# A change to a kernel

A Trainium2 kernel in Tile. Each change is traced through the code before it is run; then its result is given, and at the end why.

## The inputs

From the reference program:

~~~python
kernel_name = 'mk_adj_preln_d2_adj_64_8a1050'
~~~

The reference program's inputs, by name, type and shape:

~~~text
x: float32 [4096, 64]
adj: float32 [4096, 4096]
L0_gnn_weight: float32 [64, 64]
L0_gnn_bias: float32 [64]
L1_gnn_weight: float32 [64, 64]
L1_gnn_bias: float32 [64]
~~~

## The kernel

This version passes the check below. Parts that the changes do not touch are left out, as marked.

~~~python
import math
from contextlib import ExitStack
import numpy as np
import concourse.bass as bass
import concourse.tile as tile
from concourse import mybir
from concourse.masks import make_identity, make_lower_triangular
from concourse._compat import with_exitstack
F32 = mybir.dt.float32
BF16 = mybir.dt.bfloat16
F8 = mybir.dt.float8e4
AF = mybir.ActivationFunctionType
ALU = mybir.AluOpType
AX = mybir.AxisListType
PSUM = bass.MemoryType.PSUM
P = 128
# ... lines 17 to 28 left out
LN2 = math.log(2.0)
BIG = 128.0
W_SHIFT = 26
I32 = mybir.dt.int32
F8W = mybir.dt.float8e5
I16 = mybir.dt.int16
U8 = mybir.dt.uint8
# ... lines 36 to 53 stand in the diff
TANH_C = [-1 / 3, 2 / 15, -17 / 315, 62 / 2835, -1382 / 155925, 21844 / 6081075]
TANH_TOP = 20.0
@with_exitstack
def dense_path(
    ctx: ExitStack,
    tc: tile.TileContext,
    x: bass.AP,
    adj: bass.AP,
    w0: bass.AP,
    b0: bass.AP,
# ... lines 64 to 66 left out
):
    nc = tc.nc
    N, D = x.shape
    NB = N // P
    SB = 4
    SW = SB * P
    NS = NB // SB
    DA = D + 2
    x_v = x.rearrange("(b p) c -> p b c", p=P)
    out_v = out.rearrange("(b p) c -> p b c", p=P)
    const = ctx.enter_context(tc.tile_pool(name="const", bufs=1))
    maskp = ctx.enter_context(tc.tile_pool(name="mask", bufs=1))
    vp = ctx.enter_context(tc.tile_pool(name="vp", bufs=1, space=bass.MemoryType.DRAM))
# ... lines 80 to 100 left out
    nc.scalar.dma_start(out=b0_sb, in_=b0.partition_broadcast(P))
    b1_sb = const.tile([P, D], F32, name="b1_sb")
    nc.scalar.dma_start(out=b1_sb, in_=b1.partition_broadcast(P))
    def cols(t, n=D):
        return t.unsqueeze(2).to_broadcast([t.shape[0], t.shape[1], n])
    def layernorm_relu(pool, xin, h, sq):
# ... lines 107 to 110 left out
        nc.vector.tensor_reduce(mean, xin, AX.X, ALU.add)
        nc.vector.tensor_scalar(mean, mean, 1.0 / D, None, ALU.mult)
        nc.vector.tensor_tensor(h, xin, cols(mean), ALU.subtract)
        nc.scalar.activation(sq, h, AF.Square)
        nc.vector.tensor_reduce(ve, sq, AX.X, ALU.add)
# ... lines 116 to 122 left out
        nc.vector.scalar_tensor_tensor(h, h, 0.0, cols(r), ALU.max, ALU.mult)
    masks = [maskp.tile([P, NB, SW], F8, name=f"mask{s}") for s in range(NS)]
    v_dram = vp.tile([N, D], F32, name="v_dram")
    with ExitStack() as l0:
        keep = l0.enter_context(tc.tile_pool(name="keep", bufs=1))
# ... lines 128 to 131 left out
        rb = keep.tile([P, NB], F32, name="rb")
# ... lines 133 to 135 left out
        with tc.tile_pool(name="prep", bufs=1) as prep, tc.tile_pool(
            name="prep_ps", bufs=2, space=PSUM
        ) as pps:
# ... lines 139 to 144 left out
            nc.scalar.activation(sq, h, AF.Square)
            nc.vector.tensor_reduce(x2, sq, AX.X, ALU.add)
# ... lines 147 to 155 left out
            nc.vector.tensor_tensor(hb[:, :, 0:D], h, cols(rb), ALU.mult)
            nc.vector.tensor_tensor(hb[:, :, D : D + 1], x2.unsqueeze(2), rb.unsqueeze(2), ALU.mult)
            nc.vector.tensor_copy(hb[:, :, D + 1 : D + 2], rb.unsqueeze(2))
            nc.vector.memset(hb[:, :, DA : DA + 1], 0.0)
            for g in range(NS):
                tp = pps.tile([P, SW], F32, name="tp")
                for k in range(SB):
                    nc.tensor.transpose(tp[0:DA, bass.ts(k, P)], hb[:, g * SB + k, 0:DA], ident)
                nc.scalar.copy(lhs[:, bass.ts(g, SW)], tp[0:DA, :])
        adjp = l0.enter_context(tc.tile_pool(name="adjp", bufs=4))
        work = l0.enter_context(tc.tile_pool(name="work", bufs=4))
# ... lines 167 to 169 left out
        fin = l0.enter_context(tc.tile_pool(name="fin", bufs=1))
# ... lines 171 to 173 left out
        ps_m = l0.enter_context(tc.tile_pool(name="ps_m", bufs=2, space=PSUM))
        def group(s):
            hb2 = fin.tile([P, SB, DA], F32, name="hb2")
            blk = hb[:, bass.ts(s, SB), :]
# ... lines 178 to 180 left out
            tp = ps_m.tile([P, SW], F32, name="mi")
# ... lines 182 to 185 left out
            sp = ps_m.tile([P, SW], F32, name="mi")
# ... lines 187 to 198 left out
        def load(s, j):
            a_sb = adjp.tile([P, SB, P], F32, name="a_sb")
# ... lines 201 to 235 left out
        def transpose(t):
            a_ps = ps_a.tile([P, SW], BF16, name="a_ps")
            upper = t["a"].bitcast(BF16)
            for k in range(SB):
                nc.tensor.transpose(a_ps[:, bass.ts(k, P)], upper[:, k, 1 : 2 * P : 2], ident_b)
            nc.scalar.activation(masks[t["s"]][:, t["j"], :], a_ps, AF.Copy, saturate=False)
        def aggregate(t):
            s, j, r = t["s"], t["j"], t["r"]
            at = masks[s][:, j, :]
# ... lines 245 to 248 left out
        def finish(s, gr):
            bs = bass.ts(s, SB)
            gs = fin.tile([DA + 1, SW], F32, name="gs")
            nc.scalar.copy(gs, gr["g"][0 : DA + 1, :])
            gp = ps_m.tile([P, SW], F32, name="mi")
# ... lines 254 to 280 left out
            tp = ps_m.tile([P, SW], F32, name="mi")
            for k in range(SB):
                nc.tensor.transpose(tp[0:D, bass.ts(k, P)], tmp[:, k, :], ident)
            at = fin.tile([DA + 1, SW], F32, name="gs")
            nc.scalar.copy(at[0:D, :], tp[0:D, :])
            tr = ps_m.tile([P, SW], F32, name="mi")
# ... lines 287 to 326 left out
    l1 = ctx.enter_context(tc.tile_pool(name="l1", bufs=1))
    x1 = l1.tile([P, NB, D], F32, name="x1")
    sup = l1.tile([P, NB, 2 * D], BF16, name="sup")
# ... lines 330 to 333 left out
    before = l1.tile([P, P], BF16, name="before")
# ... lines 335 to 343 left out
    with tc.tile_pool(name="mid", bufs=1) as mid, tc.tile_pool(name="mid2", bufs=2) as mid2, tc.tile_pool(
        name="mid_ps", bufs=2, space=PSUM
    ) as mps:
# ... lines 347 to 366 left out
        nc.vector.tensor_tensor(sq, v_all, cols(th), ALU.mult)
        nc.vector.tensor_tensor(x1, x1, sq, ALU.add)
        layernorm_relu(mid, x1, h, sq)
        for g in range(NS):
            bs = bass.ts(g, SB)
            tp = mps.tile([P, SW], F32, name="tp1")
            for k in range(SB):
                nc.tensor.transpose(tp[0:D, bass.ts(k, P)], h[:, g * SB + k, :], ident)
            ht = mid2.tile([D, SW], F32, name="ht")
            nc.scalar.copy(ht, tp[0:D, :])
            sp = mps.tile([P, SB, D], F32, name="sp1")
            for k in range(SB):
                nc.tensor.matmul(
                    sp[:, k, :], lhsT=ht[:, bass.ts(k, P)], rhs=w1_sb, start=True, stop=True
# ... lines 381 to 383 left out
            parts = [sup[:, bs, 0:D], sup[:, bs, D : 2 * D], sup3[:, bs, :]]
            for n, part in enumerate(parts):
                nc.vector.tensor_copy(part, res)
                if n < 2:
                    nc.vector.tensor_tensor(res, res, part, ALU.subtract)
        nc.vector.tensor_tensor(x1, x1, b1_sb.unsqueeze(1).to_broadcast([P, NB, D]), ALU.add)
    wk = ctx.enter_context(tc.tile_pool(name="wk", bufs=8))
    fk = ctx.enter_context(tc.tile_pool(name="fk", bufs=2))
    def write(s, o_ps, pool):
        bs = bass.ts(s, SB)
        ot = fk.tile([P, SW], F32, name="ot")
        nc.scalar.mul(ot, o_ps, 2.0**W_SHIFT)
        rp = pool.tile([P, SW], F32, name=f"t{s % 4}")
# ... lines 397 to 402 left out
        nc.vector.tensor_tensor(o_sb, rpv, x1[:, bs, :], ALU.add)
        nc.sync.dma_start(out=out_v[:, bs, :], in_=o_sb)
    for half in range(2):
        with tc.tile_pool(name=f"ps_t{half}", bufs=1, space=PSUM) as ps_t, tc.tile_pool(
            name=f"ps_o{half}", bufs=1, space=PSUM
        ) as ps_o:
            groups = range(half * 4, half * 4 + 4)
            t_ps = {s: ps_t.tile([P, SW], F32, name=f"t{s % 4}") for s in groups}
            o_ps = {s: ps_o.tile([P, SW], F32, name=f"o{s % 4}") for s in groups}
            def gather(j, ws):
                for s, w in ws.items():
                    nc.tensor.matmul(
                        o_ps[s], lhsT=sup[:, j, :], rhs=w, start=(j == NB - 1), stop=(j == 0)
# ... lines 416 to 425 left out
            with tc.manual_schedule():
                prev = None
                for j in reversed(range(NB)):
# ... lines 429 to 437 left out
                    if prev is not None:
                        gather(*prev)
                    ws = {}
                    for s in groups:
                        ws[s] = wk.tile([P, SW], BF16, name="w")
# ... lines 443 to 458 left out
def kernel_body(
# ... lines 460 to 464 left out
    b0: bass.AP,
# ... lines 466 to 468 left out
):
    nc = tc.nc
    N, D = x.shape
    NB = N // P
    NQ = NB // QB
    QR = QB * P
    DT = D + 1
    NS = NB // RUN
# ... lines 477 to 483 stand in the diff
    out_v = out.rearrange("(s p l) c -> p s l c", p=P, l=RUN)
# ... lines 485 to 490 stand in the diff
    flag_d = dram.tile([1, 1], I32, name="flag_d")
    def by_rows(t):
        return t.rearrange("(p b) c -> p b c", p=P)
    with ExitStack() as fast:
        fast.enter_context(tc.block(name="lists", schedule_with_timeline_sim=True))
        const = fast.enter_context(tc.tile_pool(name="const", bufs=1))
        maskp = fast.enter_context(tc.tile_pool(name="mask", bufs=1))
# ... lines 498 to 511 left out
        nc.scalar.dma_start(out=b0_sb, in_=b0.partition_broadcast(P))
# ... lines 513 to 518 left out
        before = const.tile([P, P], BF16, name="before")
# ... lines 520 to 547 left out
        full = const.tile([P, NQ, 6], F32, name="full")
        nc.vector.memset(full, 0.0)
        bv = const.tile([P, NB], F32, name="bv")
        kap = const.tile([P, NB], F32, name="kap")
        srb = const.tile([P, NB], F32, name="srb")
        deg = const.tile([P, NB], F32, name="deg")
        ell_v = const.tile([P, NB, ELL], F32, name="ell_v")
# ... lines 555 to 562 stand in the diff
            nb = xin.shape[1]
            mean = pool.tile([P, nb], F32, name="ln_mean")
            ve = pool.tile([P, nb], F32, name="ln_ve")
            r = pool.tile([P, nb], F32, name="ln_r")
            t = pool.tile([P, nb], F32, name="ln_t")
            nc.vector.tensor_reduce(mean, xin, AX.X, ALU.add)
            nc.vector.tensor_scalar(mean, mean, 1.0 / D, None, ALU.mult)
            nc.vector.tensor_tensor(h, xin, cols(mean), ALU.subtract)
            nc.scalar.activation(sq, h, AF.Square)
            nc.vector.tensor_reduce(ve, sq, AX.X, ALU.add)
# ... lines 573 to 579 left out
            nc.vector.scalar_tensor_tensor(h, h, 0.0, cols(r), ALU.max, ALU.mult)
        def tanh_over(pool, s):
# ... lines 582 to 601 left out
            nc.vector.scalar_tensor_tensor(p, p, 1.0, n, ALU.add, ALU.subtract)
# ... lines 603 to 605 left out
        masks = [maskp.tile([P, NB, QR], F8W, name=f"mask{q}") for q in range(NQ)]
        words16 = [m.bitcast(I16) for m in masks]
        adjp = fast.enter_context(tc.tile_pool(name="adjp", bufs=3))
        lst = fast.enter_context(tc.tile_pool(name="lst", bufs=1))
        late2 = masks[NQ - 2].bitcast(F32).rearrange("p b c -> p (b c)")[:, 16 * QR // 4 :]
# ... lines 611 to 625 left out
        nc.vector.tensor_scalar(
            final, ident[:, P - 1 : P].to_broadcast([P, P]), 2.0 ** (W8_SHIFT + 1), None, ALU.mult
        )
        late = masks[NQ - 1].bitcast(F32).rearrange("p b c -> p (b c)")
        def part(at, n):
            return late[:, at : at + NB * n].rearrange("p (b c) -> p b c", c=n)
        xin = part(0, D)
        nc.sync.dma_start(out=xin.rearrange("p (s l) c -> p s l c", l=RUN), in_=x_v)
        tab = part(NB * D, DT)
        sq = part(NB * (D + DT), D)
        h = tab[:, :, 1:DT]
        class spare:
            at = NB * (2 * D + DT)
            @classmethod
            def tile(cls, shape, dt, name):
                cls.at += shape[1]
                return late[:, cls.at - shape[1] : cls.at]
        x2, ab, sg = (spare.tile([P, NB], F32, name=n) for n in ("x2", "ab", "sg"))
        layernorm_relu(spare, xin, h, sq)
        nc.scalar.activation(sq, h, AF.Square)
        nc.vector.tensor_reduce(x2, sq, AX.X, ALU.add)
# ... lines 647 to 652 left out
        nc.vector.scalar_tensor_tensor(srb, sg, -1.0, ab, ALU.add, ALU.mult)
        nc.vector.tensor_copy(tab[:, :, 0], srb)
        nc.sync.dma_start(out=by_rows(tab_d), in_=tab)
        hp = masks[NQ - 2].bitcast(BF16).rearrange("p b c -> p (b c)")[:, 0 : NB * 3 * DT]
        hp = hp.rearrange("p (b n c) -> p b n c", n=3, c=DT)
        for n in range(3):
            nc.vector.tensor_copy(hp[:, :, n, :], tab)
# ... lines 660 to 666 stand in the diff
        mid = fast.enter_context(tc.tile_pool(name="mid", bufs=1))
        tbp = fast.enter_context(tc.tile_pool(name="tbp", bufs=2))
        ps_a = fast.enter_context(tc.tile_pool(name="ps_a", bufs=2, space=PSUM))
        ps_w = fast.enter_context(tc.tile_pool(name="ps_w", bufs=1, space=PSUM))
        ps_t = fast.enter_context(tc.tile_pool(name="ps_t", bufs=1, space=PSUM))
        ps_o = fast.enter_context(tc.tile_pool(name="ps_o", bufs=1, space=PSUM))
        ps_s = fast.enter_context(tc.tile_pool(name="ps_s", bufs=1, space=PSUM))
        ps_m = fast.enter_context(tc.tile_pool(name="ps_m", bufs=1, space=PSUM))
# ... lines 675 to 681 stand in the diff
            upper = a_sb.bitcast(BF16)[:, 1 : 2 * UC : 2].rearrange("p (f l) -> p l f", l=RUN)
            a_ps = ps_a.tile([P, RUN, P], BF16, name="a_ps")
            for l in range(RUN):
                nc.tensor.transpose(a_ps[:, l, :], upper[:, l, :], ident_b)
            q, b = divmod(rb, QB)
            nc.scalar.activation(
# ... lines 688 to 693 left out
        def pack(rb, n):
            q, b = divmod(rb, QB)
            if n == 0 and rb % 2 == 0:
                st["words", rb // 2] = ps_w.tile([P, 2, NG], F32, name="words")
                nc.tensor.matmul(
                    st["words", rb // 2].rearrange("p k g -> p (k g)"),
                    lhsT=ones_r,
                    rhs=gn.unsqueeze(1).to_broadcast([1, 2, NG]),
# ... lines 702 to 704 left out
            words = st["words", rb // 2]
# ... lines 706 to 714 left out
        def fetch_words(rb):
            st["wsb", rb // 2] = lst.tile([P, 2, NG], F32, name="wsb")
            nc.scalar.copy(st["wsb", rb // 2], st["words", rb // 2])
        def search(rb):
            q, b = divmod(rb, QB)
            if b == 0:
                st["cand", q] = lst.tile([P, QB, CAND], F32, name="cand")
            src = st["wsb", rb // 2][:, rb % 2, :]
            for r in range(CAND // 8):
                top = st["cand", q][:, b, r * 8 : r * 8 + 8]
                nc.vector.max(out=top, in_=src)
                if r < CAND // 8 - 1:
                    nc.vector.match_replace(
                        out=src, in_to_replace=top, in_values=src, imm_value=0.0
                    )
        def ell_lists(rb, nb):
            q, b = divmod(rb, QB)
            w = st["cand", q][:, b : b + nb, 0:ELL]
            r2 = slice(rb, rb + nb)
            ci = lst.tile([P, 4, ELL], I32, name="ci4")[:, 0:nb]
            e = lst.tile([P, 4, ELL], I32, name="e4")[:, 0:nb]
            kk = lst.tile([P, 4, ELL], F32, name="kk4")[:, 0:nb]
            t = lst.tile([P, 4, ELL], F32, name="t4")[:, 0:nb]
# ... lines 738 to 742 left out
            nc.vector.scalar_tensor_tensor(ell_v[:, r2], kk, 0.0, t, ALU.is_ge, ALU.mult)
            nc.vector.tensor_scalar(ell_i[:, r2], ell_v[:, r2], -1.0, 0.0, ALU.add, ALU.max)
        def tail_split(q):
            cand = st["cand", q]
            fl = full[:, q, :]
            bs = bass.ts(q, QB)
            nc.vector.tensor_reduce(fl[:, 0:1], cand[:, :, CAND - 1], AX.X, ALU.max)
            nc.vector.tensor_scalar(fl[:, 0:1], fl[:, 0:1], 1.0 / NG, None, ALU.mult)
            NC = QB * CAND
            scr = mid.tile([P, 6 * NC], F32, name="scr")
            gf, e, p = (scr[:, n * NC : (n + 1) * NC].bitcast(I32) for n in range(3))
            v3 = scr[:, 3 * NC :].rearrange("p (a n b) -> p a n b", a=QB, n=3)
# ... lines 755 to 759 left out
            for n in range(3):
# ... lines 761 to 763 left out
                nc.vector.tensor_tensor(w, w, p.bitcast(F32), ALU.subtract)
                nc.vector.tensor_scalar(kk, e, -135.0, float(NG), ALU.add, ALU.mult)
                nc.vector.scalar_tensor_tensor(t, kk, 1.0, gf, ALU.add, ALU.add)
                nc.vector.scalar_tensor_tensor(
                    v3[:, :, n, :],
                    kk.rearrange("p (a b) -> p a b", a=QB),
                    0.0,
                    t.rearrange("p (a b) -> p a b", a=QB),
# ... lines 772 to 774 left out
            nc.vector.tensor_reduce(fl[:, 1:2], w, AX.X, ALU.max)
            nc.vector.tensor_scalar(fl[:, 1:2], fl[:, 1:2], 1.0 / NG, None, ALU.mult)
            ex = lst.tile([P, QB, EXTRA], F32, name="ex")
            for b in range(QB):
# ... lines 779 to 781 left out
            nc.vector.tensor_reduce(fl[:, 2:3], ex[:, :, EXTRA - 1], AX.X, ALU.max)
            tl = lst.tile([P, QB, TAILW], F32, name="tl")
            NL = CAND - ELL
            first = v3[:, :, 0, ELL:CAND]
            for dst, v in ((tl[:, :, 0:NL], first), (tl[:, :, NL:TAILW], ex)):
                nc.vector.tensor_scalar(dst, v, row_b, None, ALU.add)
                nc.vector.scalar_tensor_tensor(dst, v, 0.0, dst, ALU.is_gt, ALU.mult)
            nc.sync.dma_start(out=tl_d[q].rearrange("b p e -> p b e"), in_=tl)
            vf = v3.rearrange("p a n b -> p a (n b)")
            nc.vector.tensor_scalar(vf, vf, 0.0, None, ALU.is_gt)
            nc.vector.tensor_reduce(deg[:, bs], vf, AX.X, ALU.add)
            nc.vector.tensor_reduce(fl[:, 3:4], deg[:, bs], AX.X, ALU.max)
            nc.vector.tensor_scalar(fl[:, 3:4], fl[:, 3:4], 1.0 / MAX_DEG, None, ALU.mult)
        def tail_first(q):
            ti = lst.tile([P, 8 * TAILW], F32, name="tl")
# ... lines 797 to 799 left out
            ta = lst.tile([P, SUB], F32, name="ta")
            for r in range(SUB // 8):
                top = ta[:, r * 8 : r * 8 + 8]
                nc.vector.max(out=top, in_=ti)
                if r < SUB // 8 - 1:
                    nc.vector.match_replace(
# ... lines 806 to 885 stand in the diff
                        sel[:, k, :],
                        lhsT=mt[:, k, :],
                        rhs=u["hr"][:, k // TB, n * DT : n * DT + DT],
# ... lines 889 to 932 stand in the diff
                nc.vector.tensor_scalar(s2, w, 0.0, 2.0, ALU.is_ge, ALU.mult)
                nc.vector.scalar_tensor_tensor(qq, s2, -1.0, uu, ALU.add, ALU.add)
                nc.vector.scalar_tensor_tensor(qq, qq, Y_MIN, uu, ALU.max, ALU.mult)
                nc.scalar.activation(qq, qq, AF.Ln, scale=2.0 ** -LN_SHIFT)
                nc.scalar.activation(r, qq, AF.Exp, bias=shm_c, scale=-0.5)
                nc.scalar.activation(qq, qq, AF.Exp, bias=shp_c, scale=0.5)
                nc.vector.tensor_scalar(s2, s2, -HALF_CLIP2, CLIP2, ALU.mult, ALU.add)
            elif stage == 1:
                nc.vector.tensor_tensor(uu, uu, qq, ALU.add)
                nc.scalar.activation(uu, uu, AF.Ln, bias=1.0, scale=2.0)
            else:
                nc.vector.scalar_tensor_tensor(uu, uu, CLIP2, s2, ALU.min, ALU.max)
                nc.vector.tensor_tensor(r, uu, r, ALU.mult)
# ... lines 946 to 983 stand in the diff
                n = min(SB, nb - g)
                tp = ps_o.tile([P, SW], F32, name="o")
                for k in range(n):
                    nc.tensor.transpose(tp[0:D, bass.ts(k, P)], src[:, g + k, :], ident)
                nc.scalar.copy(ht[:, 0 : n * P], tp[0:D, 0 : n * P])
                sp = ps_w.tile([P, SB, D], F32, name="words")
                for k in range(n):
                    nc.tensor.matmul(
                        sp[:, k, :], lhsT=ht[:, bass.ts(k, P)], rhs=w_sb, start=True, stop=True
                    )
                dst(slice(g, g + n), sp[:, 0:n, :])
        def middle(m, stage):
            b0, nb = groups[m]
            bs = slice(b0, b0 + nb)
# ... lines 998 to 1010 stand in the diff
                nc.sync.dma_start(out=xq, in_=x_v[:, s0, l0 : l0 + nb, :])
                kd = mid.tile([P, QB], F32, name="kd")[:, 0:nb]
                ka = mid.tile([P, QB], F32, name="ka")[:, 0:nb]
                nc.vector.tensor_scalar(kd, deg[:, bs], DEG_MIN, None, ALU.max)
                nc.vector.reciprocal(kd, kd)
                nc.vector.tensor_tensor(kd, kd, kap[:, bs], ALU.mult)
                nc.vector.tensor_tensor(ka, kd, bv[:, bs], ALU.mult)
                nc.vector.tensor_tensor(kd, kd, y[:, :, D], ALU.mult)
                nc.vector.tensor_tensor(v, v, cols(ka), ALU.mult)
                nc.vector.tensor_tensor(hq, hq, cols(kd), ALU.mult)
                nc.vector.tensor_tensor(v, v, hq, ALU.subtract)
            elif stage == 1:
                def add_b0(gs, sp):
                    nc.vector.tensor_tensor(
                        v[:, gs, :],
                        sp,
                        b0_sb.unsqueeze(1).to_broadcast(list(sp.shape)),
                        ALU.add,
                    )
                product(m, v, w0_sb, ht, add_b0)
            elif stage == 2:
                vn = mid.tile([P, QB], F32, name="vn")[:, 0:nb]
                nc.scalar.activation(hq, v, AF.Square)
                nc.vector.tensor_reduce(vn, hq, AX.X, ALU.add)
                th = tanh_over(mid, vn)
                nc.vector.tensor_tensor(v, v, cols(th), ALU.mult)
                nc.vector.tensor_tensor(xq, xq, v, ALU.add)
                layernorm_relu(mid, xq, v, hq)
# ... lines 1039 to 1045 stand in the diff
                product(m, v, w1_sb, ht, keep)
                s, l = divmod(b0 + nb, RUN)
                if l == 0:
                    pv = ps_o.tile([P, SW], F32, name="o")[:, 0:D]
                    nc.tensor.matmul(
                        pv, lhsT=shift, rhs=st["y", s - 1][:, RUN - 1, 0:D], start=True, stop=(s == 1)
                    )
                    if s > 1:
                        nc.tensor.matmul(
                            pv, lhsT=carry, rhs=st["y", s - 2][:, RUN - 1, 0:D], start=False, stop=True
                        )
                dd = xq
                sub = ALU.subtract
                if m < 3:
                    n = nb
                    nc.vector.tensor_tensor(dd[:, 0, :], pv, v[:, 0, :], sub)
                    nc.vector.tensor_tensor(dd[:, 1:n, :], v[:, 0 : n - 1, :], v[:, 1:n, :], sub)
                elif m == 3:
                    n = nb - 1
                    nc.vector.tensor_tensor(dd[:, 0:n, :], v[:, 0:n, :], v[:, 1:nb, :], sub)
# ... lines 1066 to 1077 stand in the diff
                    if k < 2:
                        nc.vector.tensor_tensor(dd, dd, part, sub)
        def suffix(p, s):
            w = words16[p][:, bass.ts(s, RUN), :]
            for l in reversed(range(RUN - 1)):
                nc.vector.tensor_tensor(w[:, l, :], w[:, l, :], w[:, l + 1, :], ALU.add)
            tb = st["tb", p, s] = tbp.tile([P, QR], F8, name="tb")
            nc.scalar.activation(
                tb, masks[p].bitcast(U8)[:, s * RUN, :], AF.Copy, scale=1.0 / STEP, saturate=False
            )
        def ranks(p, s):
            if s == NS - 1:
                st["t", p] = ps_t.tile([P, 2, SW], F32, name="t")
            t = st["t", p]
            for n in range(2):
                if s < NS - 1:
                    nc.tensor.matmul(
                        t[:, n, :], lhsT=upto, rhs=st["tb", p, s + 1][:, bass.ts(n, SW)],
                        start=False, stop=False, skip_group_check=True,
                    )
                nc.tensor.matmul(
                    t[:, n, :], lhsT=before, rhs=st["tb", p, s][:, bass.ts(n, SW)],
                    start=(s == NS - 1), stop=True, skip_group_check=True,
                )
            base = mid.tile([P, QR], U8, name="base")
            nc.scalar.activation(
                base, t.rearrange("p n c -> p (n c)"), AF.Identity, bias=top_c, scale=-STEP
            )
            w = words16[p][:, bass.ts(s, RUN), :]
# ... lines 1107 to 1112 stand in the diff
            o = ps_a.tile([P, 2, 3 * D], F32, name="a_ps")
            for k in range(2):
                for j, b in enumerate(bl):
                    rows = bass.ts(2 * n + k, P)
# ... lines 1117 to 1123 stand in the diff
            red = blk.tile([P, 2, D], F32, name="red")
# ... lines 1125 to 1138 stand in the diff
            plan.append((when, len(plan), fn, args))
        T0, TLOAD = 6.0, 8.4
        TLOADED = T0 + TLOAD * NB
        def loaded(rb):
            return T0 + TLOAD * (rb + 1)
        for rb in range(NB):
            for n in range(NS):
                t = T0 + TLOAD * (rb + n / 4)
                at(t, load, rb, n)
                at(t + TLOAD / 4 * 1.3, pack, rb, n)
            if rb % 2:
                at(loaded(rb) + 1.0, fetch_words, rb)
                at(loaded(rb) + 2.0, search, rb - 1)
                at(loaded(rb) + 4.2, search, rb)
                nl = 2 if rb < QB else 4
                if (rb + 1) % nl == 0:
                    at(loaded(rb) + 5.0, ell_lists, rb + 1 - nl, nl)
        for q in range(NQ):
            t = loaded(q * QB + QB - 1) + 6.0
# ... lines 1158 to 1176 stand in the diff
            z = start + SH
            u_fetch = z + 3.0
            at(z, tail_rows, u)
            at(z + 1.0, differ, u)
            at(z + 4.0, weigh, u, 0)
            at(z + 5.0, weigh, u, 1)
            at(z + 6.0, weigh, u, 2)
# ... lines 1184 to 1199 stand in the diff
            t = max(t, loaded(p * QB + QB - 1) + 4.0)
            for s in reversed(range(NS)):
                at(t, suffix, p, s)
# ... lines 1203 to 1212 stand in the diff
        for when, c, p in pairs:
            t = max(t, when)
            left[p] -= 1
            for n in range(QB // 2):
                at(t, collect, c, p, n)
                t += max(1.0, 0.2 * len(sums[c]))
                if left[p] == 0 and n % 2:
                    at(t, write, p, n // 2)
        base = tc.cur_priority
        for when, _, fn, args in sorted(plan, key=lambda e: e[:2]):
            early = EARLY.get(fn.__name__, 0.0)
# ... lines 1224 to 1227 left out
        nc.vector.tensor_reduce(fm, full, AX.XY, ALU.max)
        nc.vector.tensor_scalar(fm, fm, 1.0, None, ALU.is_ge)
        fp = ps_m.tile([P, 1], F32, name="mi")
# ... lines 1231 to 1235 left out
    with tc.If(full_lists > 0):
        dense_path(tc, x, adj, w0, b0, w1, b1, out)
# ... lines 1238 to 1254 left out
~~~

## The check

Each version is built for the chip and then run in the instruction-level simulator with its race detector on. The run must end, and the outputs must be finite and agree with the reference within bounds. A version can fail by a data race, a semaphore race, a deadlock, NaN or inf, wrong values, a read of memory that it has not written, or a refusal by the build. The simulator fills memory that was never written with NaN and refuses most reads of bytes that still belong to an earlier tile. Tile gives a tile its slot at its first write; tiles of one tag take their slots in the order in which the code first writes them, while other ready work may be reordered; a deadlock over slots is found when the kernel is built.

## Change 1, to the kernel above

~~~diff
--- before.py
+++ after.py
@@ -36,18 +36,19 @@
 QB = 8
 GRP = 16
 CAND = 24
-ELL = 8
+ELL = 6
 EXTRA = 8
 RUN = 8
 TAILW = CAND - ELL + EXTRA
-SUB = 40
+SUB = 48
+DEAL = 6
 REST = 64
-TB = 2
-MAXT = 3
+TB = 3
 ROW1 = 4096.0
 ONE_SHIFT = 14
 STEP = 4.0
 TOP = 120.0
+GBUF = 2
 W8_SHIFT = 14
 MAX_DEG = 30
 TANH_LOW = 0.09
@@ -477,7 +478,8 @@
     UC = RUN * P
     NG = N // GRP
     GB = P // GRP
-    NSL = 2 * ELL + MAXT * TB
+    E2 = 2 * ELL
+    NSL = E2 + 2 * TB
     SB = 4
     SW = SB * P
     x_v = x.rearrange("(s p l) c -> p s l c", p=P, l=RUN)
@@ -485,6 +487,7 @@
     adj_v = adj.rearrange("(s p l) c -> s l p c", p=P, l=RUN)
     dram = ctx.enter_context(tc.tile_pool(name="dram", bufs=1, space=bass.MemoryType.DRAM))
     tab_d = dram.tile([N, DT], F32, name="tab_d")
+    own_d = dram.tile([P, NB, D], F32, name="own_d")
     hp_d = dram.tile([N, 3 * DT], BF16, name="hp_d")
     tl_d = [dram.tile([QB, P, TAILW], F32, name=f"tl_d{q}") for q in range(NQ)]
     ta_d = [dram.tile([P, SUB], F32, name=f"ta_d{q}") for q in range(NQ)]
@@ -555,8 +558,6 @@
         ell_i = const.tile([P, NB, ELL], I32, name="ell_i")
         tail_i = const.tile([P, NB, TB], I32, name="tail_i")
         tail_r = const.tile([P, NB, TB], F32, name="tail_r")
-        acc = const.tile([P, NB, D], F32, name="acc")
-        nc.vector.memset(acc, 0.0)
         def cols(t, n=D):
             return t.unsqueeze(2).to_broadcast([t.shape[0], t.shape[1], n])
         def layernorm_relu(pool, xin, h, sq):
@@ -660,7 +661,8 @@
             if n < 2:
                 nc.vector.tensor_tensor(tab, tab, hp[:, :, n, :], ALU.subtract)
         nc.sync.dma_start(out=by_rows(hp_d), in_=hp.rearrange("p b n c -> p b (n c)"))
-        gp = fast.enter_context(tc.tile_pool(name="gp", bufs=2))
+        gp = fast.enter_context(tc.tile_pool(name="gp", bufs=GBUF))
+        hxp = fast.enter_context(tc.tile_pool(name="hxp", bufs=1))
         blk = fast.enter_context(tc.tile_pool(name="blk", bufs=1))
         blk2 = fast.enter_context(tc.tile_pool(name="blk2", bufs=2))
         yp = fast.enter_context(tc.tile_pool(name="yp", bufs=3))
@@ -675,7 +677,7 @@
         EARLY = {"middle":30,"search":30,"fetch_words":30,"tail_rows":30,"differ":30,"weigh":30,"total":30,"total_tail":30,"ell_lists":30,"tail_split":20,"tail_first":20,"tail_second":20,"gather":30,"fetch":30}
         st = {}
         groups = [(0, 8), (8, 8), (16, 8), (24, 6), (30, 2)]
-        sums = [range(0, 8), range(8, 16), range(16, 24), range(25, 30), (24, 30, 31, None)]
+        sums = [range(0, 24), range(25, 30), (24, 30, 31, None)]
         def load(rb, n):
             a_sb = adjp.tile([P, UC], F32, name="a_sb")
             nc.sync.dma_start(out=a_sb, in_=adj_v[rb // RUN, rb % RUN, :, bass.ts(n, UC)])
@@ -806,80 +808,92 @@
                         out=ti, in_to_replace=top, in_values=ti, imm_value=0.0
                     )
             nc.vector.tensor_copy(full[:, q, 4:5], ta[:, SUB - 1 : SUB])
-            tac = lst.tile([P, 4, SUB // 4], F32, name="tac")
-            nc.vector.tensor_copy(tac, ta.rearrange("p (m k) -> p k m", k=4))
+            tac = lst.tile([P, DEAL, SUB // DEAL], F32, name="tac")
+            nc.vector.tensor_copy(tac, ta.rearrange("p (m k) -> p k m", k=DEAL))
             nc.sync.dma_start(out=ta_d[q], in_=tac.rearrange("p k m -> p (k m)"))
         def tail_second(q):
-            M = SUB // 4
+            M = SUB // DEAL
             GW = P // 8
-            tb_i = lst.tile([4 * QB, GW * M], F32, name="tb_i")
-            src = ta_d[q].rearrange("(b g) (k m) -> k b g m", g=GW, k=4)
-            for k in range(4):
-                nc.sync.dma_start(
-                    out=tb_i[k * QB : (k + 1) * QB, :].rearrange("b (g m) -> b g m", g=GW),
-                    in_=src[k],
-                )
-            tb = lst.tile([4 * QB, REST], F32, name="tb")
-            for r in range(REST // 8):
-                top = tb[:, r * 8 : r * 8 + 8]
+            NP = DEAL * QB
+            tb_i = lst.tile([NP, GW * M], F32, name="tb_i")
+            src = ta_d[q].rearrange("(b g o) (k m) -> o k b g m", g=GW // 2, o=2, k=DEAL)
+            for k in range(DEAL):
+                dst = tb_i[k * QB : (k + 1) * QB, :].rearrange("b (g o m) -> o b g m", g=GW // 2, o=2)
+                for o in range(2):
+                    nc.sync.dma_start(out=dst[o], in_=src[o, DEAL - 1 - k if o else k])
+            tb = lst.tile([64, REST + 8], F32, name="tb")
+            for r in range(REST // 8 + 1):
+                top = tb[0:NP, r * 8 : r * 8 + 8]
                 nc.vector.max(out=top, in_=tb_i)
-                if r < REST // 8 - 1:
+                if r < REST // 8:
                     nc.vector.match_replace(
                         out=tb_i, in_to_replace=top, in_values=tb_i, imm_value=0.0
                     )
-            nc.vector.tensor_copy(full[0 : 4 * QB, q, 5:6], tb[:, REST - 1 : REST])
-            lt = lst.tile([32, REST], F32, name="lt")
-            nc.vector.transpose(lt, tb)
-            lv = lt.rearrange("p (s t n b) -> p s n b t", s=2, t=TB, n=2)
+            nc.vector.tensor_copy(full[0:NP, q, 5:6], tb[0:NP, REST : REST + 1])
+            lt = lst.tile([64, REST], F32, name="lt")
+            nc.vector.transpose(lt, tb[:, 0:REST])
             li = lst.tile([P, QB, TB], I32, name="li")
-            for n in range(2):
-                for k in range(2):
-                    lo = n * 64 + k * 32
-                    nc.vector.tensor_copy(li[lo : lo + 32], lv[:, k, n])
+            for x, t, n, a, c, k in (
+                (0, 0, 3, 0, 0, 0), (1, 0, 3, 0, 1, 0), (2, 0, 2, 1, 0, 0), (2, 2, 1, 1, 1, 0),
+                (3, 0, 1, 0, 0, 3), (3, 1, 1, 0, 1, 3), (3, 2, 1, 1, 1, 1),
+            ):
+                nc.vector.tensor_copy(
+                    li[32 * x : 32 * x + 32, :, t : t + n],
+                    lt[32 * a : 32 * a + 32, 32 * c + k * QB : 32 * c + (k + n) * QB].rearrange(
+                        "p (t b) -> p b t", b=QB
+                    ),
+                )
             bs = bass.ts(q, QB)
             nc.vector.tensor_scalar(tail_i[:, bs], li, N - 1, None, ALU.bitwise_and)
             nc.vector.tensor_scalar(li, li, 12, None, ALU.logical_shift_right)
             nc.vector.tensor_copy(tail_r[:, bs], li)
         def fetch(u):
-            rb = u["ell"]
-            u["hi"] = hi = blk2.tile([P, 2, D], F32, name="hi")
-            nc.scalar.dma_start(out=hi, in_=by_rows(tab_d)[:, rb : rb + 2, 1:DT])
-            if u["tail"]:
-                t0, nt = u["tail"]
-                u["hr"] = hr = blk.tile([P, MAXT, 3 * DT], BF16, name="hr")
-                nc.scalar.dma_start(out=hr[:, 0:nt, :], in_=by_rows(hp_d)[:, t0 : t0 + nt, :])
+            if u["ell"] is not None:
+                rb = u["ell"]
+                u["hi"] = hi = blk2.tile([P, 2, D], F32, name="hi")
+                nc.scalar.dma_start(out=hi, in_=by_rows(tab_d)[:, rb : rb + 2, 1:DT])
+            if u["tail"] is not None:
+                t0 = u["tail"]
+                u["hr"] = hr = blk.tile([P, 2, 3 * DT], BF16, name="hr")
+                nc.scalar.dma_start(out=hr, in_=by_rows(hp_d)[:, t0 : t0 + 2, :])
         def gather(u):
-            rb = u["ell"]
             g = u["g"] = gp.tile([P, NSL, DT], F32, name="g")
-            idx = [ell_i[:, rb + b, s : s + 1] for b in range(2) for s in range(ELL)]
-            if u["tail"]:
-                t0, nt = u["tail"]
-                idx += [tail_i[:, t0 + b, t : t + 1] for b in range(nt) for t in range(TB)]
-            for k, i in enumerate(idx):
+            idx = []
+            if u["ell"] is not None:
+                rb = u["ell"]
+                idx += [(b * ELL + s, ell_i[:, rb + b, s : s + 1]) for b in range(2) for s in range(ELL)]
+            if u["tail"] is not None:
+                t0 = u["tail"]
+                idx += [
+                    (E2 + b * TB + t, tail_i[:, t0 + b, t : t + 1])
+                    for b in range(2) for t in range(TB)
+                ]
+            for k, i in idx:
                 nc.gpsimd.indirect_dma_start(
                     out=g[:, k, :],
                     out_offset=None,
                     in_=tab_d,
                     in_offset=bass.IndirectOffsetOnAxis(ap=i, axis=0),
                 )
-            u["ns"] = len(idx)
+            u["a"] = 0 if u["ell"] is not None else E2
+            u["z"] = NSL if u["tail"] is not None else E2
         def tail_rows(u):
-            if not u["tail"]:
+            if u["tail"] is None:
                 return
-            t0, nt = u["tail"]
-            nb = nt * TB
-            oh = u["oh"] = blk.tile([P, MAXT * TB, P], BF16, name="oh")
-            row = tail_r[:, t0 : t0 + nt].rearrange("p b t -> p (b t)")
+            t0 = u["tail"]
+            nb = 2 * TB
+            oh = u["oh"] = blk.tile([P, nb, P], BF16, name="oh")
+            row = tail_r[:, t0 : t0 + 2].rearrange("p b t -> p (b t)")
             for k in range(nb):
-                nc.gpsimd.tensor_scalar(
+                nc.vector.tensor_scalar(
                     oh[:, k, :], row128, row[:, k : k + 1], None, ALU.is_equal
                 )
-            mp = ps_m.tile([P, MAXT * TB, P], BF16, name="mi")
+            mp = ps_m.tile([P, nb, P], BF16, name="mi")
             for k in range(nb):
                 nc.tensor.transpose(mp[:, k, :], oh[:, k, :], ident_b)
-            mt = blk.tile([P, MAXT * TB, P], BF16, name="mt")
-            nc.scalar.copy(mt[:, 0:nb], mp[:, 0:nb])
-            sel = u["sel"] = ps_s.tile([P, MAXT * TB, DT], F32, name="sel")
+            mt = blk.tile([P, nb, P], BF16, name="mt")
+            nc.scalar.copy(mt, mp)
+            sel = u["sel"] = ps_s.tile([P, nb, DT], F32, name="sel")
             for k in range(nb):
                 for n in range(3):
                     nc.tensor.matmul(
@@ -889,44 +903,48 @@
                         start=(n == 0),
                         stop=(n == 2),
                     )
-        E2 = 2 * ELL
         def differ(u):
-            g, rb, ns = u["g"], u["ell"], u["ns"]
+            g, rb, a, z = u["g"], u["ell"], u["a"], u["z"]
             d = u["d"] = blk.tile([P, NSL, DT], F32, name="d")
-            nc.vector.tensor_tensor(
-                d[:, 0:E2, 0:D].rearrange("p (b s) c -> p b s c", b=2),
-                g[:, 0:E2, 1:DT].rearrange("p (b s) c -> p b s c", b=2),
-                u["hi"].unsqueeze(2).to_broadcast([P, 2, ELL, D]),
-                ALU.subtract,
-            )
             w = u["w"] = blk.tile([P, NSL], F32, name="w")
-            nc.vector.tensor_tensor(
-                w[:, 0:E2].rearrange("p (b s) -> p b s", b=2),
-                g[:, 0:E2, 0].rearrange("p (b s) -> p b s", b=2),
-                srb[:, rb : rb + 2].unsqueeze(2).to_broadcast([P, 2, ELL]),
-                ALU.mult,
-            )
-            if ns > E2:
-                sel = u["sel"][:, 0 : ns - E2]
+            if rb is not None:
                 nc.vector.tensor_tensor(
-                    d[:, E2:ns, 0:D], g[:, E2:ns, 1:DT], sel[:, :, 1:DT], ALU.subtract
-                )
-                nc.vector.tensor_tensor(w[:, E2:ns], g[:, E2:ns, 0], sel[:, :, 0], ALU.mult)
+                    d[:, 0:E2, 0:D].rearrange("p (b s) c -> p b s c", b=2),
+                    g[:, 0:E2, 1:DT].rearrange("p (b s) c -> p b s c", b=2),
+                    u["hi"].unsqueeze(2).to_broadcast([P, 2, ELL, D]),
+                    ALU.subtract,
+                )
+                nc.vector.tensor_tensor(
+                    w[:, 0:E2].rearrange("p (b s) -> p b s", b=2),
+                    g[:, 0:E2, 0].rearrange("p (b s) -> p b s", b=2),
+                    srb[:, rb : rb + 2].unsqueeze(2).to_broadcast([P, 2, ELL]),
+                    ALU.mult,
+                )
+                nc.vector.scalar_tensor_tensor(
+                    w[:, 0:E2], ell_v[:, rb : rb + 2].rearrange("p b s -> p (b s)"), 0.0,
+                    w[:, 0:E2], ALU.is_gt, ALU.mult,
+                )
+            if u["tail"] is not None:
+                sel = u["sel"]
+                nc.vector.tensor_tensor(
+                    d[:, E2:z, 0:D], g[:, E2:z, 1:DT], sel[:, :, 1:DT], ALU.subtract
+                )
+                nc.vector.tensor_tensor(w[:, E2:z], g[:, E2:z, 0], sel[:, :, 0], ALU.mult)
             rj = u["rj"] = blk.tile([P, NSL], F32, name="rj")
-            wn = w[:, 0:ns]
-            nc.vector.scalar_tensor_tensor(rj[:, 0:ns], wn, -1.0, wn, ALU.mult, ALU.max)
-            nc.scalar.activation(g[:, 0:ns, 1:DT], d[:, 0:ns, 0:D], AF.Square)
+            wn = w[:, a:z]
+            nc.vector.scalar_tensor_tensor(rj[:, a:z], wn, -1.0, wn, ALU.mult, ALU.max)
+            nc.scalar.activation(g[:, a:z, 1:DT], d[:, a:z, 0:D], AF.Square)
         def weigh(u, stage):
-            d, ns = u["d"], u["ns"]
+            d, a, z = u["d"], u["a"], u["z"]
             if stage == 0:
                 for n in ("u", "q_", "r", "dd", "s2"):
                     u[n] = blk.tile([P, NSL], F32, name=n)
             w, rj, uu, qq, r, dd, s2 = (
-                u[n][:, 0:ns] for n in ("w", "rj", "u", "q_", "r", "dd", "s2")
+                u[n][:, a:z] for n in ("w", "rj", "u", "q_", "r", "dd", "s2")
             )
             if stage == 0:
-                d2 = d[:, 0:ns, D]
-                nc.vector.tensor_reduce(d2, u["g"][:, 0:ns, 1:DT], AX.X, ALU.add)
+                d2 = d[:, a:z, D]
+                nc.vector.tensor_reduce(d2, u["g"][:, a:z, 1:DT], AX.X, ALU.add)
                 nc.vector.tensor_tensor(uu, rj, d2, ALU.mult)
                 nc.vector.tensor_scalar(dd, uu, U_MIN, -U_SLOPE, ALU.min, ALU.mult)
                 nc.vector.tensor_scalar(uu, uu, U_MIN, None, ALU.max)
@@ -946,38 +964,31 @@
                 nc.vector.scalar_tensor_tensor(r, dd, U_SLOPE * U_MIN, r, ALU.add, ALU.add)
                 nc.vector.tensor_tensor(r, r, rj, ALU.mult)
         def total(u):
-            d, rb, ns, r = (u[k] for k in ("d", "ell", "ns", "r"))
-            q, b = divmod(rb, QB)
-            if b == 0:
-                st["y", q] = yp.tile([P, QB, DT], F32, name="y")
-            if ns > E2:
-                t0, nt = u["tail"]
-                mr = blk.tile([P, MAXT * TB, P], F32, name="mr")
-                nc.vector.tensor_tensor(
-                    mr[:, 0 : nt * TB], u["oh"][:, 0 : nt * TB], cols(r[:, E2:ns], P), ALU.mult
-                )
-                ag = u["ag"] = ps_s.tile([P, MAXT * TB, DT], F32, name="sel")
-                for k in range(nt * TB):
+            d, rb, r = (u[k] for k in ("d", "ell", "r"))
+            if u["tail"] is not None:
+                mr = blk.tile([P, 2 * TB, P], F32, name="mr")
+                nc.vector.tensor_tensor(mr, u["oh"], cols(r[:, E2:NSL], P), ALU.mult)
+                ag = u["ag"] = ps_s.tile([P, 2, DT], F32, name="sel")
+                for k in range(2 * TB):
                     nc.tensor.matmul(
                         ag[:, k // TB, :], lhsT=mr[:, k, :], rhs=d[:, E2 + k, :],
                         start=(k % TB == 0), stop=(k % TB == TB - 1),
                     )
-            re = r[:, 0:E2]
-            nc.vector.scalar_tensor_tensor(
-                re, ell_v[:, rb : rb + 2].rearrange("p b s -> p (b s)"), 0.0, re,
-                ALU.is_gt, ALU.mult,
-            )
-            nc.vector.tensor_tensor(d[:, 0:E2], d[:, 0:E2], cols(re, DT), ALU.mult)
+            if rb is None:
+                return
+            q, b = divmod(rb, QB)
+            if b == 0:
+                st["y", q] = yp.tile([P, QB, DT], F32, name="y")
+            nc.vector.tensor_tensor(d[:, 0:E2], d[:, 0:E2], cols(r[:, 0:E2], DT), ALU.mult)
             sv = d[:, 0:E2].rearrange("p (b s) c -> p b s c", b=2)
-            for n in (4, 2, 1):
-                dst = sv[:, :, 0:n] if n > 1 else st["y", q][:, b : b + 2, :].unsqueeze(2)
-                nc.vector.tensor_tensor(dst, sv[:, :, 0:n], sv[:, :, n : 2 * n], ALU.add)
+            nc.vector.tensor_tensor(sv[:, :, 0:3], sv[:, :, 0:3], sv[:, :, 3:6], ALU.add)
+            nc.vector.tensor_tensor(sv[:, :, 0], sv[:, :, 0], sv[:, :, 1], ALU.add)
+            nc.vector.tensor_tensor(st["y", q][:, b : b + 2, :], sv[:, :, 0], sv[:, :, 2], ALU.add)
         def total_tail(u):
-            if u["tail"]:
-                t0, nt = u["tail"]
-                q, b = divmod(t0, QB)
-                y = st["y", q][:, b : b + nt, :]
-                nc.vector.tensor_tensor(y, y, u["ag"][:, 0:nt], ALU.add)
+            if u["tail"] is not None:
+                q, b = divmod(u["tail"], QB)
+                y = st["y", q][:, b : b + 2, :]
+                nc.vector.tensor_tensor(y, y, u["ag"], ALU.add)
         def product(m, src, w_sb, ht, dst):
             nb = src.shape[1]
             for g in range(0, nb, SB):
@@ -998,13 +1009,10 @@
             y = st["y", b0 // QB][:, b0 % QB : b0 % QB + nb, :]
             v = y[:, :, 0:D]
             if stage == 0:
-                st["hx", m] = adjp.tile([P, UC], F32, name="a_sb")
+                st["hx", m] = hxp.tile([P, 2, max(nb * D, min(nb, SB) * P)], F32, name=f"hx{m // 4}")
             hx = st["hx", m]
-            ht = hx[0:D, 0:SW]
-            hq, xq = (
-                hx[:, k * SW : k * SW + nb * D].rearrange("p (b c) -> p b c", b=nb)
-                for k in range(2)
-            )
+            ht = hx[0:D, 0, :]
+            hq, xq = (hx[:, k, 0 : nb * D].rearrange("p (b c) -> p b c", b=nb) for k in range(2))
             if stage == 0:
                 nc.sync.dma_start(out=hq, in_=by_rows(tab_d)[:, bs, 1:DT])
                 s0, l0 = divmod(b0, RUN)
@@ -1039,7 +1047,11 @@
                 nc.vector.tensor_tensor(
                     xq, xq, b1_sb.unsqueeze(1).to_broadcast([P, nb, D]), ALU.add
                 )
-                nc.vector.tensor_tensor(acc[:, bs, :], acc[:, bs, :], xq, ALU.add)
+                if m < 3:
+                    nc.sync.dma_start(out=own_d[:, bs, :], in_=xq)
+                else:
+                    a = st["acc", 1][:, b0 - 2 * QB : b0 - 2 * QB + nb, :]
+                    nc.vector.tensor_tensor(a, a, xq, ALU.add)
             else:
                 def keep(gs, sp):
                     nc.scalar.copy(v[:, gs, :], sp)
@@ -1066,12 +1078,20 @@
                 else:
                     n = 4
                     ys = st["y", NS - 1][:, :, 0:D]
-                    dd = hx[:, SW : SW + n * D].rearrange("p (b c) -> p b c", b=n)
+                    dd = hx[:, 1, 0 : n * D].rearrange("p (b c) -> p b c", b=n)
                     nc.vector.tensor_tensor(dd[:, 0, :], pv, ys[:, 0, :], sub)
                     nc.vector.tensor_tensor(dd[:, 1:3, :], ys[:, 5:7, :], ys[:, 6:8, :], sub)
                     nc.vector.tensor_copy(dd[:, 3, :], ys[:, 7, :])
                 dd = dd[:, 0:n, :]
-                sup = st["sup", m] = blk.tile([P, n, 3 * D], BF16, name=f"sup{m % 2}")
+                if m < 2:
+                    sup = blk.tile([P, n, 3 * D], BF16, name=f"sup{m}")
+                elif m == 2:
+                    sup = adjp.tile([P, UC], F32, name="a_sb").bitcast(BF16)[:, 0 : n * 3 * D]
+                    sup = sup.rearrange("p (b c) -> p b c", b=n)
+                else:
+                    sup = gp.tile([P, NSL, DT], F32, name="g").bitcast(BF16).rearrange("p s c -> p (s c)")
+                    sup = sup[:, 0 : n * 3 * D].rearrange("p (b c) -> p b c", b=n)
+                st["sup", m] = sup
                 for k in range(3):
                     part = sup[:, :, k * D : k * D + D]
                     nc.vector.tensor_copy(part, dd)
@@ -1107,6 +1127,12 @@
             nc.vector.tensor_tensor(
                 w, base.bitcast(I16).unsqueeze(1).to_broadcast([P, RUN, QR // 2]), w, ALU.subtract
             )
+        def fetch_own(h):
+            a = st["acc", h] = adjp.tile([P, UC], F32, name="a_sb").rearrange("p (b c) -> p b c", c=D)
+            n = 2 * QB - QB * h
+            nc.sync.dma_start(out=a[:, 0:n, :], in_=own_d[:, 2 * QB * h : 2 * QB * h + n, :])
+            if h:
+                nc.vector.memset(a[:, n:, :], 0.0)
         def collect(c, p, n):
             bl = sums[c]
             nb = len(bl)
@@ -1117,7 +1143,7 @@
                     nc.tensor.matmul(
                         o[:, k, :],
                         lhsT=final if b is None else masks[p][:, b, rows],
-                        rhs=st["sup", c][:, j, :],
+                        rhs=st["sup", j // QB if c == 0 else c + 2][:, j % QB, :],
                         start=(j == 0),
                         stop=(j == nb - 1),
                     )
@@ -1125,14 +1151,15 @@
             nc.vector.tensor_reduce(
                 red, o.rearrange("p k (n c) -> p k c n", n=3), AX.X, ALU.add
             )
-            a = acc[:, p * QB + 2 * n : p * QB + 2 * n + 2, :].rearrange("p k c -> p (k c)")
+            h, lo = divmod(p * QB + 2 * n, 2 * QB)
+            a = st["acc", h][:, lo : lo + 2, :].rearrange("p k c -> p (k c)")
             nc.vector.scalar_tensor_tensor(
                 a, red.rearrange("p k c -> p (k c)"), 2.0**-W8_SHIFT, a, ALU.mult, ALU.add
             )
         def write(p, n):
             b = p * QB + n * SB
             nc.sync.dma_start(
-                out=out_v[:, p, n * SB : n * SB + SB, :], in_=acc[:, b : b + SB, :]
+                out=out_v[:, p, n * SB : n * SB + SB, :], in_=st["acc", b // (2 * QB)][:, b % (2 * QB) : b % (2 * QB) + SB, :]
             )
         plan = []
         def at(when, fn, *args):
@@ -1158,19 +1185,24 @@
             at(t, tail_split, q)
             at(t + 12.0, tail_first, q)
             at(t + 20.0, tail_second, q)
-        tails = {4: (0, 3), 5: (3, 3), 6: (6, 2)}
-        for q in range(1, NQ):
-            for n, (b, m) in enumerate(((0, 3), (3, 3), (6, 2))):
-                tails[4 + 3 * q + n] = (q * QB + b, m)
-        units = [{"ell": 2 * n, "tail": tails.get(n)} for n in range(NB // 2)]
+        units = [{"ell": 2 * n, "tail": None} for n in range(NB // 2)]
+        units += [{"ell": None, "tail": None} for n in range(QB // 2)]
+        for n in range(NB // 2):
+            units[n + QB // 2]["tail"] = 2 * n
         t = 46.0
         u_fetch = 0.0
         SH = 6.0
         ready, todo = {}, []
         for n, u in enumerate(units):
-            lists = u["ell"] + 2 if u["ell"] < QB else (u["ell"] // 4 + 1) * 4
-            start = max(t, loaded(lists - 1) + 6.0)
-            took = 1.26 * (E2 + (u["tail"][1] * TB if u["tail"] else 0))
+            start = t
+            if u["ell"] is not None:
+                lists = u["ell"] + 2 if u["ell"] < QB else (u["ell"] // 4 + 1) * 4
+                start = max(start, loaded(lists - 1) + 6.0)
+            if u["tail"] is not None:
+                start = max(start, loaded(u["tail"] // QB * QB + QB - 1) + 34.0)
+            took = 1.26 * (
+                (E2 if u["ell"] is not None else 0) + (2 * TB if u["tail"] is not None else 0)
+            )
             t = start + took
             at(u_fetch, fetch, u)
             at(start, gather, u)
@@ -1184,16 +1216,19 @@
             at(z + 7.0, total, u)
             at(z + 8.0, total_tail, u)
             for k, (m, z0) in enumerate(todo):
-                at(z + z0, middle, m, k % 4)
-                ready[m] = z + z0 + 3.0
+                w = max(z, TLOADED + 3.0) if m == 2 else z
+                at(w + z0, middle, m, k % 4)
+                ready[m] = w + z0 + 3.0
             todo = []
             for m, (g0, nb) in enumerate(groups):
-                if u["tail"] and m not in ready and g0 + nb <= sum(u["tail"]):
+                if u["tail"] is not None and m not in ready and g0 + nb <= u["tail"] + 2:
                     todo += [(m, z0) for z0 in (1.5, 4.5, 5.5, 7.5)]
                     ready[m] = 0.0
         for k, (m, z0) in enumerate(todo):
             at(z + 9.0 + z0, middle, m, k % 4)
             ready[m] = z + 9.0 + z0 + 3.0
+        for h in range(2):
+            at(max(ready[2], TLOADED + 4.0) + h, fetch_own, h)
         made = {}
         t = loaded(QB - 1) + 4.0
         for p in range(NQ):
@@ -1203,10 +1238,9 @@
                 at(t + 4.0, ranks, p, s)
                 t += 8.0
             made[p] = t + 6.0
+        when0 = [max(ready[2], TLOADED + 4.0) + 3.0, ready[3], ready[4]]
         pairs = sorted(
-            (max(ready[c], made[p]), c, p)
-            for c in range(len(sums))
-            for p in range(NQ)
+            (max(when0[c], made[p]), c, p) for c in range(len(sums)) for p in range(NQ)
         )
         t = 0.0
         left = {p: len(sums) for p in range(NQ)}
~~~

### Trace

1. Hunks in order. `sums` and `groups` give NB = 32; the shift by 12 gives N = 4096; UC = 1024, NQ = 4; D = 64 since `fetch_own` needs UC / D = 16; DT = 65.
- Constants: ELL 6, SUB 48, DEAL 6, TB 3, TAILW 26.
- E2 = 12, NSL = 18 (was 22).
- New DRAM tile `own_d`; SBUF `acc` and its memset removed.
- New pool `hxp` (bufs 1); `gp` stays at 2.
- `sums` merges the first three ranges.
- `tail_first`/`tail_second`: six-way deal, `tb_i` [48,128], `tb` [64,72], `lt` [64,64], seven copies into `li`.
- `fetch`, `gather`, `tail_rows`, `differ`, `weigh`, `total`: ranges `a:z`; `is_equal` moves to VectorE; the `ell_v` mask moves to `w`; new 6-way sum.
- `middle`: `hx` from `hxp`; `xq` goes to `own_d` or `st["acc", 1]`; `sup` borrows tags `a_sb` and `g`.
- `fetch_own`, `collect`, `write`: accumulators in `a_sb` slots.
- Plan: 20 units, tails lag four units.

2. The deal. `tac` is [128, 6, 8], 48 columns, matching `ta_d`. `src` splits 128 rows as b 8 × g 8 × o 2. For each k in 0..5 and o in 0..1 a DMA fills `tb_i[8k : 8k+8]`, 8 g × 8 m columns. Partitions 0..47 and all 128 columns are written before the first `max`.

3. Who writes `tb`? The tile is `lst.tile([64, REST + 8], F32, name="tb")`. Its only writer is `nc.vector.max(out=top, ...)` with `top = tb[0:NP, r * 8 : r * 8 + 8]` and NP = 6 × 8 = 48. Trip r = 0 writes columns 0..7, r = 4 columns 32..39, r = 8 columns 64..71, always on partitions 0..47. The flag copy reads `tb[0:NP, REST : REST + 1]`, which trip 8 wrote.

4. Does the next reader stay inside those partitions? `nc.vector.transpose(lt, tb[:, 0:REST])` reads partitions 0..63, columns 0..63. Partitions 48..63 have no writer: the printed function body is complete and holds no memset of `tb`. The old tile had `4 * QB` = 32 partitions, all written by `max`. The `tb` of `suffix` is in pool `tbp`, another tile. So the transpose reads 16 partitions × 256 bytes that this tile never wrote, already for q = 0 at plan time loaded(7) + 6 + 20 = 99.2. This does not depend on the schedule.

5. Does that content travel further? The Trainium skill, "VectorE: DVE Perf Modes", states that the VectorE transpose works on independent 32×32 blocks, so `lt[32a+i, 32c+j] = tb[32a+j, 32c+i]`. Rows 48..63 land in `lt[32:64]`, columns 16..31 and 48..63. The copies with a = 1 read columns 0..15 (`(2,0,2,1,0,0)`), 32..39 (`(2,2,1,1,1,0)`) and 40..47 (`(3,2,1,1,1,1)`). None touches the unwritten part, so no NaN reaches `li`. The seven copies fill t = 0..2 in all four quadrants: 48 × 64 = 3072 = 128 × 8 × 3. The fault is the read itself, not a spoiled output.

6. PSUM sizes. `mp` is 6 × 128 × 2 = 1536 bytes, `sel` 6 × 65 × 4 = 1560, `ag` 520; each fits a 2 KiB bank. The `ag` groups run k = 0..2, then k = 3..5; the second `start` follows the end of the first group, so no partial sum is cut. In `collect`, c = 0 runs j = 0..23 for one k before the next k begins.

7. SBUF. `acc` frees 8192 bytes per partition. `hx0` adds 2 × 512 × 4 = 4096 and `hx1` 2 × 256 × 4 = 2048; `g` and `d` shrink by 1040 bytes per slot. The total falls.

8. Ranges per unit. Units 0..3 have a = 0, z = 12; units 4..15 have 0..18; units 16..19 have 12..18. `gather` writes exactly those rows of `g`; `differ` and `weigh` read `a:z` only, and `total` returns on `rb is None` before it reads `d[:, 0:E2]`. The sum adds s+3 onto s, then 1 onto 0, then 2: all six terms. A masked `w` gives `rj` = 0, and the last line `r = r * rj` zeroes the weight; `U_MIN` and `Y_MIN` floor the `Ln` input. The moved `is_equal` has SBUF operands only, legal on VectorE.

9. Views in `middle`. For m = 3, nb = 6, the width is max(384, 512) = 512, enough for `ht[:, 0 : 512]`. For m = 4 the width is 256; `ht` needs 256 and `dd` needs 4 × 64 = 256, an exact fit. `sup` for m = 2 needs 1536 bf16 of 2048; m = 3 needs 960 of 2340. `collect` reads `sup` rows j % 8: eight for c = 0, five for c = 1 (n = nb − 1 = 5), four for c = 2, each written.

10. Accumulator order. Unit 4 starts at loaded(11) + 6 = 112.8 and the mixed units take 22.68, so unit 16 starts near 385. Group 2 becomes due at unit 15 (tail 22) and is planned on z of unit 16: `own_d` rows 16..23 are written at z + 5.5, `fetch_own` runs at z + 10.5 and z + 11.5. Group 3 is planned on unit 19, stage 2 at z + 22.68 + 5.5, after `st["acc", 1]` exists. Rows 0..7 of that tile come from the DMA and rows 8..15 from `memset(a[:, n:, :], 0.0)`; m = 3 adds into 8..13 and m = 4 into 14..15. `own_d` is a pool tile, so Tile orders its write before its read, and the overwrite `dd = xq` after the store.

11. Slots. Can the borrowed tags form a cycle? `a_sb` has three slots; `sup` 2, `acc` 0 and `acc` 1 take them after the last `load`, and nothing asks for a fourth. `g` has two; `sup` 3 and 4 are written after the gather of unit 19, whose `g` is freed by its `weigh`. `y` has three: `y` 3 is first written by `total` of unit 12 at z + 7.0, while `y` 0 is last read by the `carry` matmul of `middle(1, 3)` at z + 7.5. That stage needs `y` 1, `hx0`, `o`, `words` and `sup1`, none of which waits on unit 12's `total`, so it is ready work that can go first. No cycle appears in the printed lines. Lines 797 to 799 and 1224 to 1227 are left out.

12. Weighing. Steps 6 to 11 give no refusal and no deadlock; the `y` slot is the tightest place and it closes. The one fault that is certain on every schedule is `nc.vector.transpose(lt, tb[:, 0:REST])` reading partitions 48..63 of `tb`, which no instruction writes. Step 5 shows the values are dropped afterwards, so NaN in an output is not expected. The forecast is a failure at the first `tail_second`, as a read of unwritten memory.

Verdict before the run: it reads memory that it has not written, or goes out of bounds (chance of passing: 14 in 100).

### Result

The version read memory that it had not written, or went out of bounds.

~~~text
RuntimeError: Attempt to read data for sbuf tensor tb_1629 (id: 161) accessed memory that's partially uninitialized
~~~

## Trying a fix

Step 4 found this fault: the message's `tb_1629` is the [64, 72] `tb` of `tail_second`, "partially uninitialized" because `max` writes partitions 0..47 and the transpose reads 0..63. A memset of `tb` before the loop supplies partitions 48..63; the transpose keeps its whole 32-row blocks.

~~~diff
--- before.py
+++ after.py
@@ -823,4 +823,5 @@
                     nc.sync.dma_start(out=dst[o], in_=src[o, DEAL - 1 - k if o else k])
             tb = lst.tile([64, REST + 8], F32, name="tb")
+            nc.vector.memset(tb, 0.0)
             for r in range(REST // 8 + 1):
                 top = tb[0:NP, r * 8 : r * 8 + 8]
~~~

The memset covers all 64 partitions and 72 columns, starts at partition 0, and precedes every `max` in program order, so the transpose reads only written bytes. It adds four VectorE instructions and no space; the first write of `tb` moves slightly earlier, behind the previous group's transpose. The remaining risk is a fault that this one hid: the borrowed `a_sb` and `g` slots, or wrong values from the six-way deal. Chance of passing: 83 in 100.

The patched version passed the check.

The run confirms that the read of unwritten memory is gone and that no second fault stops this check; the patched version was not run on a chip. The memset only quiets the check: every byte the transpose reads now has a writer, and no used value changes. It gives up no part of the change; partitions 0..47 are written once more than needed. The printed lines show no other place to mend.

## Why change 1 failed

The deciding rule is the check's: a VectorE transpose's read may not cover memory that is partially unwritten, even where the values read are dropped later, as step 5 shows they are. Before the change the tile had `4 * QB` = 32 partitions, and `max` filled all of them, so the transpose had no padding rows to read. By the code the unwritten bytes reach no used value, so only the check objects; on a chip this is not run.

The trace in hindsight. Step 4 decided it, with the writers that step 3 counted. Step 5 took the element mapping from the skill's 32×32 block statement; the patched version's pass agrees with it in the simulator. That version differs by the memset alone, so in this check it also settles the doubts of steps 6 to 11: bank sizes, SBUF space, accumulator order and the `y`, `g` and `a_sb` slots. Step 11 rested partly on left-out lines, among them those after `base = tc.cur_priority`, and step 8 on the unprinted values of `U_MIN` and `Y_MIN`. The trace named no second fault, and the run showed none.

To carry over. When a tile's partition count is rounded up to a multiple of 32 for a VectorE transpose, compare the partitions the transpose reads with those its writers cover. For this check, the padding rows that it reads need a write even if their results are discarded.
